# A change to a kernel

A Trainium2 kernel in raw Bass. Each change is traced through the code before it is run; then its result is given, and at the end why.

## The inputs

From the reference program:

~~~python
kernel_name = 'mk_decoder_postln_d1_seqx_r4_331bc4'
~~~

The reference program's inputs, by name, type and shape:

~~~text
x: float32 [16, 112, 1024]
ctx_4096: float32 [16, 375, 1024]
L0_attn_Wqkv: float32 [1024, 768]
L0_attn_bqkv: float32 [768]
L0_attn_Wo: float32 [256, 1024]
L0_attn_bo: float32 [1024]
L0_xattn_Wq: float32 [1024, 1024]
L0_xattn_bq: float32 [1024]
L0_xattn_Wk: float32 [1024, 1024]
L0_xattn_bk: float32 [1024]
L0_ffn_gate_qweight: int32 [128, 2752]
L0_ffn_gate_scales: float32 [8, 2752]
L0_ffn_gate_qzeros: int32 [8, 344]
L0_ffn_gate_g_idx: int32 [1024]
L0_ffn_up_qweight: int32 [128, 2752]
L0_ffn_up_scales: float32 [8, 2752]
L0_ffn_up_qzeros: int32 [8, 344]
L0_ffn_up_g_idx: int32 [1024]
L0_ffn_down_qweight: int32 [344, 1024]
L0_ffn_down_scales: float32 [21, 1024]
L0_ffn_down_qzeros: int32 [21, 128]
L0_ffn_down_g_idx: int32 [2752]
~~~

## The kernel

This version passes the check below. Parts that the changes do not touch are left out, as marked.

~~~python
from contextlib import ExitStack
import numpy as np
import concourse.bass as bass
from concourse import mybir
F32 = mybir.dt.float32
F16 = mybir.dt.float16
BF16 = mybir.dt.bfloat16
I32 = mybir.dt.int32
U32 = mybir.dt.uint32
ALU = mybir.AluOpType
ACT = mybir.ActivationFunctionType
AX = mybir.AxisListType
RMAX = bass.bass_isa.ReduceOp.max
P = 128
EPS = 1e-5
PASSES = ((0, 0), (0, 1), (1, 0))
def decoder_layer(nc, t_in, out):
    x_d, ctx_d = t_in["x"], t_in["ctx_4096"]
    NB, S, D = x_d.shape
# ... lines 20 to 24 left out
    KC = D // P
    HC = HD // P
    GB = 4
    NG = NB // GB
    TG = GB * S
    NT = NB * S
    NI = -(-FF // P)
    FP = NI * P
    LASTC = FF - (NI - 1) * P
    TT = NT // P
    HALF = 512
    CP = [min(P, CTX - c * P) for c in range(-(-CTX // P))]
# ... lines 37 to 43 stand in the diff
    assert NG == 4 and NB % GB == 0 and TG <= 512 and D == 2 * HALF and NI % 2 == 0 and TT % 2 == 0 and KC == 8 and LASTC == P // 2
    assert 4 * GU == 32 and 3 * GD <= 64 and GD <= 32 and FF // 8 * GU == 64 * QZ and GU * FF % P == 0 and FF % 64 == 0
    x1_d = nc.dram_tensor("x1_scratch", (NT, D), F32).ap()
# ... lines 47 to 54 left out
    with ExitStack() as ctx:
# ... lines 56 to 59 left out
        ARENA = 203 * 1024
        arena = sb("arena", [P, ARENA // 4], F32)
        def carve(byte, shape, dt):
            size = {F32: 4, I32: 4, U32: 4, F16: 2, BF16: 2}[dt]
            n = int(np.prod(shape)) * size
            assert byte % 4 == 0 and n % 4 == 0 and byte + n <= ARENA, (byte, n)
            v = arena[:, byte // 4:(byte + n) // 4]
            if dt is not F32:
                v = v.bitcast(dt)
            if len(shape) == 2:
                v = v.rearrange("p (a b) -> p a b", b=shape[1])
            elif len(shape) == 3:
                v = v.rearrange("p (a b c) -> p a b c", b=shape[1], c=shape[2])
            elif len(shape) == 4:
                v = v.rearrange("p (a b c d) -> p a b c d", b=shape[1], c=shape[2], d=shape[3])
            return v
# ... lines 76 to 80 left out
        at_yo = at_xt + KC * TG * 4
        at_gt = at_yo + 2 * D * 4
        at_m = at_gt + KC * TG * 4
# ... lines 84 to 131 left out
        assert at_tmp + 4 * D + 2 * FF <= at_ctxt
# ... lines 133 to 152 left out
        assert at_xb + 2 * sum(NX) + 2 + 2 * FP <= at_tab
        SUMS = KC * NT * 4
        xsum = [carve(at_rest + i * SUMS // 2, [2, KC, NF], F16) for i in range(2)]
# ... lines 156 to 161 stand in the diff
        qw = [[carve(at_f + (s * 2 + m) * 4 * P, [P], U32) for m in range(2)] for s in range(2)]
        at_f += 16 * P
        wbuf_d = carve(at_f, [D], F32)
        at_f += 4 * D
# ... lines 166 to 172 stand in the diff
        h_f = carve(at_f, [TG], F32)
        g_a = [carve(at_f + (1 + i) * TG * 4, [TG], F32) for i in range(2)]
# ... lines 175 to 183 stand in the diff
        wdt = [carve(at_rest + (1 - k) * SUMS // 2, [NWT // 2, 2, D], F16) for k in range(2)]
        wdb = carve(at_x2t + 16 * D, [NI - 2 - NWT, 2, D], F16)
        assert NWT * 4 * D <= SUMS and 16 * D + (NI - 2 - NWT) * 4 * D <= at_tab
# ... lines 187 to 193 left out
        assert NI * 4 * P <= at_rest - at_pair and NI * 4 * P <= OPS * 8 * P * 2
# ... lines 195 to 224 left out
        assert used[0] <= 192, used[0]
# ... lines 226 to 292 left out
        s_tb, TB0 = s_xb, NB
        s_th, TH0 = s_ol, HC * NG
        s_tl, TL0 = s_woh, HC
        s_tt, TT0 = s_xs[0:2], 16 * NG
# ... lines 297 to 312 left out
        def known(n, limit):
            return isinstance(n, int) and n < limit
        def batches(g, has):
            for b in range(GB):
                n = g * GB + b
                yield b, n, (lambda k, b=b: has or b + k < GB)
        def mixed(i):
# ... lines 320 to 325 stand in the diff
            return t, t // 2, p < 2 if mixed(i) else p % 2 == 0
        T = {}
        @block.vector
        def _(dve):
# ... lines 330 to 337 left out
            def norm_stats(y, k, summed, first):
                n = y.shape[0]
                for h in range(2):
                    dve.wait_ge(summed, first + h)
                    dve.bn_stats(st[0:n, 6 * h:6 * h + 6], y[:, h * HALF:(h + 1) * HALF]).then_inc(s_st, 1)
# ... lines 343 to 346 left out
                dve.tensor_scalar(ve[0:n, :], mv[0:n, 1:2], EPS, None, ALU.add).then_inc(s_eps, 1)
            def x1_lo(n, b):
                dve.wait_ge(s_x1h, n + 1)
                dve.scalar_tensor_tensor(x1p[0:S, b % 2, 1, :], yo[0:S, b % 2, :], XS, x1p[0:S, b % 2, 0, :],
                                         ALU.mult, ALU.subtract).then_inc(s_x1l, 1)
            def norm_apply(y, k, done):
                n = y.shape[0]
                dve.wait_ge(s_rstd, k + 1)
                dve.tensor_scalar(y, y, mv[0:n, 0:1], rstd[0:n, :], ALU.subtract, ALU.mult).then_inc(done, 1)
            def x_lo(g, places):
                for k in places:
                    c = KC - 1 - k
                    dve.wait_ge(s_xh, KC * g + k + 1)
                    dve.scalar_tensor_tensor(xtp[:, 1, c, :], bk[xt_bank[k % 4]][:, 0:TG], fx, xtp[:, 0, c, :],
                                             ALU.mult, ALU.subtract).then_inc(s_xl, 1)
# ... lines 362 to 390 left out
            def self_attention(g, more, beside=()):
# ... lines 392 to 411 left out
                for p in range(2):
                    dve.wait_ge(s_v, 2 * g + p + 1)
                    dve.scalar_tensor_tensor(v_sb[0:S, 2 * p:2 * p + 2, :],
                                             bk[4 + p][0:S, :].rearrange("p (b d) -> p b d", b=2), kq[0:S, :],
                                             vb_b[0:S, :].unsqueeze(1).to_broadcast([S, 2, HD]), ALU.mult,
                                             ALU.add).then_inc(s_ve, 1)
                dve.wait_ge(s_pt, g + 1)
                dve.tensor_copy(pt[0:S, :, :], bk[4][0:S, 0:TG].rearrange("p (b k) -> p b k", b=GB)).then_inc(s_pte, 1)
                if more:
                    x_lo(g + 1, range(KC // 2))
                for c in range(HC):
                    dve.wait_ge(s_oh, HC * g + c + 1)
                    dve.scalar_tensor_tensor(otp[:, 1, c, :], bk[3 - c][:, 0:TG], fo, otp[:, 0, c, :], ALU.mult,
                                             ALU.subtract).then_inc(s_ol, 1)
# ... lines 426 to 431 left out
                for b in range(GB):
# ... lines 433 to 437 left out
                    for h in range(2):
                        cols = slice(h * HALF, (h + 1) * HALF)
                        dve.wait_ge(s_w, 2 * n + h + 1)
                        dve.scalar_tensor_tensor(yo[0:S, b % 2, cols], bk[4 + 2 * (b % 2) + h][0:S, :], ko[0:S, :],
                                                 xr[0:S, b % 2, cols], ALU.mult, ALU.add).then_inc(s_y, 1)
# ... lines 443 to 536 left out
            def wo_split():
# ... lines 538 to 544 left out
                for c in range(HC):
                    dve.wait_ge(s_woh, c + 1)
                    dve.scalar_tensor_tensor(wop[:, c, 1, :], wo[:, c, :], fww[:, 1:2], wop[:, c, 0, :], ALU.mult,
                                             ALU.subtract).then_inc(s_wol, 1)
# ... lines 549 to 569 left out
            for k in range(KC):
                c = KC - 1 - k
                dve.wait_ge(s_wph, k + 1)
                dve.scalar_tensor_tensor(wqp[:, c, 1, :], wqkv[:, c, :], fww[:, 0:1], wqp[:, c, 0, :], ALU.mult,
                                         ALU.subtract).then_inc(s_wpl, 1)
# ... lines 575 to 586 left out
            def row_term(n, b):
                dve.wait_ge(s_xr3[b % 2], slot_fills(n, b))
                dve.tensor_tensor_reduce(psum[0:S, 0:D], xr3[0:S, b % 2, :], u_b[0:S, :], 1.0, 0.0,
                                         ALU.mult, ALU.add, rr[0:S, b:b + 1]).then_inc(s_re, 1)
            def softmax_in(n, b):
# ... lines 592 to 596 left out
                dve.tensor_scalar(sp_[0:S, 0:CTX], bk[5][0:S, 0:CTX], il[0:S, b:b + 1], rr[0:S, b:b + 1],
                                  ALU.mult, ALU.add).then_inc(s_le, 1)
# ... lines 599 to 608 left out
            def context_largest(n):
                dve.wait_ge(s_cr, n + 1)
                dve.tensor_reduce(pwc, rows_of_max[0 if known(n, 2) else 1], AX.X, ALU.max).then_inc(s_cf, 1)
# ... lines 612 to 624 left out
            def context_lo(n, b, c):
                dve.wait_ge(s_ch, CC * n + c + 1)
                dve.scalar_tensor_tensor(cxp[b % 2][0:CP[c], c, 1, :], cx[0:CP[c], c, :], fc[0:CP[c], b:b + 1],
                                         cxp[b % 2][0:CP[c], c, 0, :], ALU.mult, ALU.subtract).then_inc(s_cl, 1)
# ... lines 629 to 634 left out
            def add_attended(n, b):
# ... lines 636 to 645 left out
                for h in range(2):
                    cols = slice(h * HALF, (h + 1) * HALF)
                    dve.wait_ge(s_at, 2 * n + h + 1)
                    dve.scalar_tensor_tensor(y[:, cols], bk[6 + h][0:S, :], rc3[0:S, b:b + 1],
                                             xr3[0:S, b % 2, cols], ALU.mult, ALU.add).then_inc(s_y3, 1)
# ... lines 651 to 718 left out
            for c in reversed(range(KC)):
                dve.wait_ge(s_mh, KC - c)
                dve.scalar_tensor_tensor(mp[:, c, 1, :], m32[:, c, :], fm, mp[:, c, 0, :], ALU.mult,
                                         ALU.subtract).then_inc(s_ml, 1)
# ... lines 723 to 749 left out
            def scaled(q, kind, done=None):
                w = wbuf_d if kind == 2 else wf32[:, kind * D:(kind + 1) * D]
# ... lines 752 to 758 left out
                dve.tensor_tensor(w, w.bitcast(U32), zeros, ALU.subtract).then_inc(s_dq, 1)
# ... lines 760 to 764 left out
            def weight_sums(q, j):
                part = [wf32[:, k * HALF:(k + 1) * HALF] for k in range(OPS)]
                g1, g2, u1, u2, s1, s2, s4 = part
                count = CM0 + 3 * (j - NP)
                dve.wait_ge(s_wf, q)
                dve.wait_ge(s_cmb, count + 1)
                dve.tensor_tensor(s1, u1, u2, ALU.add).then_inc(s_cmb, 1)
                dve.tensor_tensor(u1, g1, u1, ALU.subtract)
                dve.wait_ge(s_cmb, count + 2)
                dve.tensor_tensor(s2, s1, g1, ALU.subtract).then_inc(s_cmb, 1)
                dve.wait_ge(s_cmb, count + 3)
                dve.tensor_tensor(s4, g2, s2, ALU.subtract).then_inc(s_wf, 1)
# ... lines 777 to 783 left out
            def hidden_lo(i, p):
# ... lines 785 to 789 left out
                cols = slice(t * TG, (t + 1) * TG)
                dve.tensor_tensor(h_st[0:n, 1, cols], h_f[0:n, :], h_st[0:n, 0, cols], ALU.subtract).then_inc(s_hl, 1)
            def hidden(i, t):
                if is_last(i):
                    dve.wait_ge(s_uo, t + 1)
                else:
# ... lines 796 to 826 stand in the diff
            def product_in(v, k):
                dve.wait_ge(s_pr, PR0 + 7 * v + k)
            def summed(v, k):
                dve.wait_ge(s_ad, AD0 + 7 * v + k)
            def six(v, b, bank):
                dve.wait_ge(s_cp, CP0 + v + 1)
                product_in(v, 2)
                dve.tensor_tensor(g_c, bank[1], g_a[b], ALU.add).then_inc(s_ad, 1)
            def quarters_second(v, b, bank):
                product_in(v, 4)
                summed(v, 1)
                dve.tensor_tensor(g_b, bank[3], g_c, ALU.add).then_inc(s_ad, 1)
                dve.tensor_tensor(g_c, bank[2], g_c, ALU.add).then_inc(s_ad, 1)
                summed(v, 2)
                dve.tensor_tensor(g_d, bank[2], g_b, ALU.add).then_inc(s_ad, 1)
                product_in(v, 5)
                summed(v, 3)
                dve.tensor_tensor(g_c, bank[0], g_c, ALU.add).then_inc(s_ad, 1)
            def gate_first(v, b, bank):
                product_in(v, 6)
                dve.tensor_tensor(g_a[b], bank[1], g_a[b], ALU.add).then_inc(s_ad, 1)
            def up_first(v, b, bank):
                product_in(v, 7)
                summed(v, 2)
# ... lines 851 to 857 stand in the diff
                six(v, 0, bank)
                if not last:
                    masked(q + 1, 1, 1 - s, e + s)
                quarters_second(v, 0, bank)
                if not last:
                    scaled(q + 1, 1, s_cmb)
                gate_first(v, 0, bank)
                summed(v, 4)
                hidden_f32(i, 0, g_d, g_c)
                up_first(v, 0, bank)
                hidden_lo(i, 0)
                summed(v, 7)
                hidden_f32(i, 1, g_b, g_a[0])
                if not last:
                    weight_sums(q + 1, i + 1)
                hidden_lo(i, 1)
                v, bank = v + 1, mixed_banks(s, 1)
                six(v, 1, bank)
                dequant(down_no(i), 2, s, i)
                quarters_second(v, 1, bank)
                gate_first(v, 1, bank)
                summed(v, 4)
                hidden_f32(i, 2, g_d, g_c)
                hidden_lo(i, 2)
                up_first(v, 1, bank)
                summed(v, 7)
                hidden_f32(i, 3, g_b, g_a[1])
                hidden_lo(i, 3)
            dequant(0, 0, 0, 0)
            dequant(1, 1, 0, 0)
# ... lines 888 to 896 stand in the diff
            chunk(NI - 1, 1, NI // 2 - 1, False)
            with dve.Fori(0, TT // 2) as e:
                for s in range(2):
# ... lines 900 to 902 left out
                    for c in range(2):
                        cols = slice(c * HALF, (c + 1) * HALF)
                        dve.wait_ge(s_d, 2 * tile + c + 1)
                        dve.scalar_tensor_tensor(yf[s][:, cols], bk[2 * s + c], inv_d, xf[s][:, cols],
                                                 ALU.mult, ALU.add).then_inc(s_y5, 1)
# ... lines 908 to 910 left out
        def _(pool):
# ... lines 912 to 925 left out
            def add_bo(g, b):
                pool.wait_ge(s_xr[b % 2], 16 * (2 * g + b // 2 + 1))
                pool.tensor_tensor(xr[0:S, b % 2, :], xr[0:S, b % 2, :], bo_b[0:S, :], ALU.add).then_inc(s_xb, 1)
# ... lines 929 to 954 left out
            for k, w in enumerate((KC // 2, KC // 4, KC // 8)):
                pool.wait_ge(s_pv, k + 2)
                pool.tensor_tensor(pc[:, 0:w], pc[:, 0:w], pc[:, w:2 * w], ALU.add).then_inc(s_pv, 1)
            pool.wait_ge(s_pv, 5)
            def m_chunk(e, i):
# ... lines 960 to 963 left out
                for k, w in enumerate((D // 2, D // 4, D // 8)):
                    pool.wait_ge(s_uc, 4 * m + k + 1)
                    to = part[:, 0:w] if w > P else acc_u[:, bass.ds(m * P, P)]
                    pool.tensor_tensor(to, part[:, 0:w], part[:, w:2 * w], ALU.add).then_inc(s_uc, 1)
# ... lines 968 to 971 left out
                pool.tensor_tensor(acc_v, acc_v, part, ALU.add).then_inc(s_pu, 1)
# ... lines 973 to 977 left out
            def g_lo(k, y, q):
                t = slice(q * 2 * S, (q + 1) * 2 * S)
                pool.wait_ge(s_ge, k + 1)
                pool.tensor_tensor(gtp[:, 1, y, t], g_f, gtp[:, 0, y, t], ALU.subtract).then_inc(s_gl, 1)
            def x2_lo(n):
                pool.wait_ge(s_hi, n + 1)
                pool.tensor_tensor(x2p[0:S, 1, :], x2f[0:S, :], x2p[0:S, 0, :], ALU.subtract).then_inc(s_lo, 1)
            def cross_attention(g, more):
                for b, n, has in batches(g, more):
                    if not known(n, 1):
# ... lines 988 to 991 left out
                    if not known(n, 1):
# ... lines 993 to 1000 left out
            with pool.Fori(1, NG - 1) as g:
                cross_attention(g, True)
            cross_attention(NG - 1, False)
            def low_part_of_last(q):
# ... lines 1005 to 1008 left out
                pool.tensor_tensor(wds[1][0:LASTC, 1, :], wbuf_d[0:LASTC, :], wds[1][0:LASTC, 0, :],
                                   ALU.subtract).then_inc(s_wl, 1)
            def low_of_operands(s, lo, hi):
                dst = wgu[s][:, lo * 4:hi * 4, :, :]
                return pool.tensor_tensor(dst[:, :, 1, :], wf32[:, lo * HALF:hi * HALF].rearrange("p (c n) -> p c n", n=P),
                                          dst[:, :, 0, :], ALU.subtract)
            def low_part(q, s, kind, sums=False):
                pool.wait_ge(s_wh, q + 1)
                if kind == 2:
                    ins = pool.tensor_tensor(wds[s][:, 1, :], wbuf_d, wds[s][:, 0, :], ALU.subtract)
# ... lines 1019 to 1026 left out
            inverse_std(2 * NB - 1, S)
            x2_lo(NB - 1)
            def row_sums(p):
# ... lines 1030 to 1060 stand in the diff
            chunk(NI - 1, 1, False)
            with pool.Fori(NLN, NLN + TT) as k:
                inverse_std(k, P)
        @block.scalar
        def _(act):
            act.sem_inc(s_me, 2)
            def x_hi(g, places):
                for k in places:
                    act.wait_ge(s_xt, KC * g + k + 1)
                    act.activation(xtp[:, 0, KC - 1 - k, :], bk[xt_bank[k % 4]][:, 0:TG], ACT.Identity, scale=fx).then_inc(s_xh, 1)
            def x1_hi(n, b, filled):
                act.wait_ge(s_n, n + 1)
                act.wait_ge(s_x1o[b % 2], 16 * filled)
                act.activation(x1p[0:S, b % 2, 0, :], yo[0:S, b % 2, :], ACT.Identity, scale=XS).then_inc(s_x1h, 1)
            def self_attention(g, more):
                act.wait_ge(s_gf, 5 * g + 5)
                for f in range(2 * HC):
                    act.wait_ge(s_qk, 2 * HC * g + f + 1)
                    act.activation(qkt[:, f, :], bk[2 + f % 2][:, 0:TG], ACT.Identity, scale=kq,
                                   bias=bqk[:, f:f + 1]).then_inc(s_qke, 1)
                    if f == 0 and not known(g, 1):
                        x1_hi(g * GB - 1, GB - 1, 2 * g)
                if known(g, 1):
                    act.wait_ge(s_wf1, T["fwo"])
                    for c in range(HC):
                        act.activation(wop[:, c, 0, :], wo[:, c, :], ACT.Identity, scale=fww[:, 1:2]).then_inc(s_woh, 1)
                act.wait_ge(s_nm, g + 1)
                for b in range(GB):
                    act.activation(pr[0:S, b, :], bk[2][0:S, b * S:(b + 1) * S], ACT.Exp, scale=HD ** -0.5,
# ... lines 1090 to 1093 left out
                for c in range(HC):
                    act.wait_ge(s_o, HC * g + c + 1)
                    act.activation(otp[:, 0, c, :], bk[3 - c][:, 0:TG], ACT.Identity, scale=fo).then_inc(s_oh, 1)
# ... lines 1097 to 1103 left out
            for k in range(KC):
# ... lines 1105 to 1107 left out
                act.activation(wqp[:, c, 0, :], wqkv[:, c, :], ACT.Identity, scale=fww[:, 0:1]).then_inc(s_wph, 1)
# ... lines 1109 to 1114 left out
            def m_chunk(e, i, more):
# ... lines 1116 to 1119 left out
                act.activation(m32[:, bass.ds(2 * e + i, 1), :].rearrange("p a b -> p (a b)"),
                               psum[:, i * 1024:(i + 1) * 1024], ACT.Identity).then_inc(s_me, 1)
            def g_out(k, y, q):
                act.wait_ge(s_g, k + 1)
                act.activation(gtp[:, 0, y, q * 2 * S:(q + 1) * 2 * S], bk[2 + y % 2][:, 0:2 * S], ACT.Identity,
                               scale=kg, bias=v2s[:, y:y + 1])
# ... lines 1126 to 1129 left out
            def context_hi(n, b, c):
                if c == 0:
                    act.wait_ge(s_cf, 4 * n + 4)
                act.activation(cxp[b % 2][0:CP[c], c, 0, :], cx[0:CP[c], c, :], ACT.Identity,
                               scale=fc[0:CP[c], b:b + 1]).then_inc(s_ch, 1)
            def x2_hi(n, b):
# ... lines 1136 to 1138 left out
                act.activation(x2f[0:S, :].rearrange("p (c q) -> p c q", c=KC),
                               yo[0:S, b % 2, :].rearrange("p (q c) -> p c q", c=KC), ACT.Identity,
                               scale=XF).then_inc(s_x2f, 1)
# ... lines 1142 to 1144 left out
                act.activation(x2p[0:S, 0, :], x2f[0:S, :], ACT.Identity).then_inc(s_hi, 1)
# ... lines 1146 to 1180 left out
            act.activation(c0[0:S, :], bk[6][0:S, KC:KC + 1], ACT.Identity).then_inc(s_v2e, 1)
            act.wait_ge(s_fs, T["fm"])
            act.wait_ge(s_me, KC + 2)
            for c in reversed(range(KC)):
                if c < KC - 2:
                    act.wait_ge(s_ml, KC - 2 - c)
                act.activation(mp[:, c, 0, :], m32[:, c, :], ACT.Identity, scale=fm).then_inc(s_mh, 1)
# ... lines 1188 to 1198 left out
            with act.Fori(1, NG - 1) as g:
                cross_attention(g, True)
            cross_attention(NG - 1, False)
            def high_of_operands(s, lo, hi):
                return act.activation(wgu[s][:, lo * 4:hi * 4, 0, :],
                                      wf32[:, lo * HALF:hi * HALF].rearrange("p (c n) -> p c n", n=P), ACT.Identity)
            def high_part(q, s, kind, stored=None):
                act.wait_ge(s_wf, q + 1)
                if kind == 2:
                    if stored is not None:
                        act.wait_ge(s_wds[s], WS0 + 16 * stored)
                    act.activation(wds[s][:, 0, :], wbuf_d, ACT.Identity).then_inc(s_wh, 1)
                else:
                    high_of_operands(s, 2 * kind, 2 * kind + 2).then_inc(s_wh, 1)
            def silu(p, gate, n=P):
                act.activation(gate[0:n, :], gate[0:n, :], ACT.Silu, scale=inv_g[0:n, :]).then_inc(s_si, 1)
            def hidden_hi(i, p):
# ... lines 1216 to 1220 left out
                act.activation(h_st[0:n, 0, t * TG:(t + 1) * TG], h_f[0:n, :], ACT.Identity).then_inc(s_hh, 1)
            def hidden(i, t):
                joint = is_last(i)
                n = LASTC if joint else P
                act.wait_ge(s_gp, 4 * (i if i < NP else NP) + t + 1)
                act.wait_ge(s_hf, 4 * i + t + 2)
                act.activation(g_act[0:n, :], bk[t % 2][0:n, 0:TG], ACT.Silu, scale=inv_g[0:n, :]).then_inc(s_si, 1)
# ... lines 1228 to 1240 stand in the diff
                high_of_operands(s, 2, 4).then_inc(s_wh, 1)
            def chunk(i, s, more):
                q = 3 * i + 2
# ... lines 1244 to 1273 stand in the diff
                act.wait_ge(s_ad, AD0 + 7 * v + 5)
                silu(0, g_c)
                act.wait_ge(s_ad, AD0 + 7 * v + 6)
                silu(1, g_a[0])
                hidden_hi(i, 0)
                hidden_hi(i, 1)
                v = v + 1
                first_copied(i, v, 1, mixed_banks(s, 1))
                if not last:
                    high_sums(q + 1, 1 - s)
                high_part(down_no(i), s, 2, e)
                act.wait_ge(s_ad, AD0 + 7 * v + 5)
                silu(2, g_c)
                act.wait_ge(s_ad, AD0 + 7 * v + 6)
                silu(3, g_a[1])
                hidden_hi(i, 2)
                hidden_hi(i, 3)
            for m in range(2):
                high_part(m, 0, m)
# ... lines 1293 to 1299 stand in the diff
            chunk(NI - 1, 1, False)
        @block.tensor
        def _(pe):
# ... lines 1303 to 1313 left out
            def product(out, pairs, last=None):
# ... lines 1315 to 1318 left out
            def self_attention(g, more):
                pe.wait_ge(s_xl, KC * (g + 1))
                if known(g, 1):
                    for c in reversed(range(KC)):
                        pe.wait_ge(s_wpl, KC - c)
                        for f in range(2):
                            for w, a in PASSES:
                                mm = pe.matmul(bk[2 + f][:, 0:TG], wqp[:, c, w, f * P:(f + 1) * P], xtp[:, a, c, :],
# ... lines 1327 to 1330 left out
                for f in range(2 if known(g, 1) else 0, 2 * HC):
                    if f >= 2:
                        pe.wait_ge(s_qke, 2 * HC * g + f - 1)
                    product(bk[2 + f % 2][:, 0:TG], [(wqp[:, c, w, f * P:(f + 1) * P], xtp[:, a, c, :])
# ... lines 1335 to 1339 left out
                if not known(g, 1):
# ... lines 1341 to 1421 left out
            def g_chunk(k):
                pair, y = divmod(k, KC)
                pe.wait_ge(s_ge, k - 1)
                pe.wait_ge(s_x1t[pair], 32)
# ... lines 1426 to 1504 left out
            def gather_down(q, i):
                pe.wait_ge(s_sc, 16 * (i + 1))
                free_banks(q)
                for h in range(2):
                    for k, base in enumerate((2048, 3072)):
                        rows_ = slice(64 * k, 64 * k + 64)
                        mm = pe.matmul(psum[:, base + h * HALF:base + (h + 1) * HALF], selc[rows_, :],
                                       tab_d[rows_, h * HALF:(h + 1) * HALF], start=True, stop=True)
                mm.then_inc(s_ga, 1)
            def chunk(i, s, e, more):
                pe.wait_ge(s_wl, max(3 * i, 1))
                joint = is_last(i)
                for t in range(4):
                    cols = slice(t * TG, (t + 1) * TG)
# ... lines 1519 to 1521 left out
                    for m, done in ((0, s_gp), (1, s_up))[:1 if joint else 2]:
                        if t == 0 and m == 1:
                            pe.wait_ge(s_wl, max(3 * i, 1) + 1)
                        product(bk[2 * m + t % 2][:, 0:TG],
# ... lines 1526 to 1534 left out
            def rows_operand(name, a, c, b):
                cols = slice(b * TG, (b + 1) * TG)
                if name in ("X11", "X21", "X22"):
                    k, t = "12".index(name[1]), "12".index(name[2])
                    return x2t[:, a, k * KC // 2 + c, t * NF + b * TG:t * NF + (b + 1) * TG]
                i, k = dict(T2=(0, 0), T4=(0, 1), T1=(1, 0), T3=(1, 1))[name]
                return xsum[i][:, a, k * KC // 2 + c, cols]
            def seventh(out, s, weights, rows_, b):
                at = 4 * WEIGHTS[weights]
# ... lines 1544 to 1550 stand in the diff
                    if b == 0:
                        pe.wait_ge(s_wl, 3 * i)
                    else:
                        for k in range(2):
                            pe.wait_ge(s_tt[k], TT0 + 8 * NB)
                    pe.wait_ge(s_ad, AD0 + 7 * v - 5)
                    seventh(bank[0], s, "G1", "X11", b)
                    if b == 0:
                        if last:
                            gather_last(3 * i + 2, 1 - s, e + s)
                        else:
                            gather_gu(3 * i + 2, 0, 1 - s, e + s)
                        pe.wait_ge(s_wl, 3 * i + 1)
                    pe.wait_ge(s_ad, AD0 + 7 * v - 2)
                    seventh(bank[1], s, "S2", "T2", b)
                    if b == 1:
                        gather_down(down_no(i), i)
                    pe.wait_ge(s_ad, AD0 + 7 * v - 1)
                    seventh(bank[2], s, "S1", "T1", b)
                    pe.wait_ge(s_ad, AD0 + 7 * v)
                    seventh(bank[3], s, "S3", "T3", b)
                    if b == 0 and not last:
                        gather_gu(3 * i + 3, 1, 1 - s, e + s)
                    pe.wait_ge(s_cp, CP0 + v + 1)
                    seventh(bank[0], s, "S4", "X22", b)
                    pe.wait_ge(s_ad, AD0 + 7 * v + 1)
                    seventh(bank[1], s, "G2", "X21", b)
                    pe.wait_ge(s_ad, AD0 + 7 * v + 4)
                    seventh(bank[2], s, "U2", "T4", b)
# ... lines 1580 to 1584 left out
            pe.wait_ge(s_x2t, 16 * (NB - GB))
            for i in range(NP):
                chunk(i, i % 2, i // 2, True)
# ... lines 1588 to 1594 stand in the diff
            chunk(NI - 1, 1, NI // 2 - 1, False)
            pe.wait_ge(s_h0, 32)
            def down_tile(tile, s, e):
                if known(tile, 2) and s == 1:
                    pe.wait_ge(s_ht[1], 16)
                elif not known(tile, 2):
                    pe.wait_ge(s_ht[s], 16 * (e + s))
                for c in range(2):
                    if known(tile, 2):
# ... lines 1604 to 1606 left out
                    cols = slice(c * HALF, (c + 1) * HALF)
                    for i in range(NI):
                        for k, (lo, hi) in enumerate(WD_GROUPS):
                            if known(tile, 1) and c == 0 and i == lo:
                                pe.wait_ge(s_wdl[k], WL0 + 16)
                        if known(tile, 1) and c == 0 and i == NI - 1:
# ... lines 1613 to 1622 left out
            with pe.Fori(1, TT // 2) as e:
# ... lines 1624 to 1626 left out
        def _(sp):
# ... lines 1628 to 1758 left out
            def cross_attention(g, more):
                for b, n, has in batches(g, more):
# ... lines 1761 to 1767 left out
                    if has(1):
                        if not known(n, 1):
# ... lines 1770 to 1779 left out
                    if not known(n, 1):
# ... lines 1781 to 1784 left out
                    if known(n, 3):
# ... lines 1786 to 1797 left out
            with sp.Fori(1, NG - 1) as g:
# ... lines 1799 to 1811 left out
                             wds[s].rearrange("p l d -> p (l d)")).then_inc(s_wds[s], 16)
            def load_wd(k):
                lo, hi = WD_GROUPS[k]
# ... lines 1815 to 1828 stand in the diff
                    of = h_st[:, l, u * NT // 2:(u + 1) * NT // 2].rearrange("p (t c) -> p t c", c=P)
                    to = h_d[half, :, bass.ds(i, 1), l, :].rearrange("t p o c -> p t (o c)")
# ... lines 1831 to 1833 left out
            def chunk(i, s, w_down, w_next):
# ... lines 1835 to 1837 left out
                sp.wait_ge(s_wl, parts)
                if 1 <= i < NI - 1:
                    store_wd(i - 1, 1 - s)
# ... lines 1841 to 1851 stand in the diff
                    sp.wait_ge(s_pr, PR0 + 14 * (NI - 1 - NP) - 3)
                    load_wd(0)
                    load_first_tile()
                for u in range(2):
# ... lines 1856 to 1865 stand in the diff
                        load_wd(1)
                        sp.wait_ge(s_pr, PR0 + 14 * (NI - 1 - NP))
                        for k in range(2, 4):
                            load_wd(k)
            def mixed_chunk(i, s, w_next):
                parts = 3 * i + 2
                sp.wait_ge(s_wf, parts)
                sp.wait_ge(s_wh, parts)
                sp.wait_ge(s_wl, parts)
                sp.sem_inc(s_due, 1)
                store_wd(i - 1, 1 - s)
                load_down(i, P)
                if w_next:
                    load_chunk(i + 2, s, w_next)
                for u, p in ((1, 2), (0, 3)):
                    sp.wait_ge(s_hh, 4 * i + p + 2)
                    sp.wait_ge(s_hl, 4 * i + p + 2)
                    sp.sem_inc(s_due, 1)
                    store_h(i, u)
            store_x2(NB - 1, (NB - 1) % 2)
            load_x2t(NB - 1)
            for i in range(2):
# ... lines 1888 to 1898 stand in the diff
            mixed_chunk(NI - 3, 1, LASTC)
            mixed_chunk(NI - 2, 0, 0)
            chunk(NI - 1, 1, LASTC, 0)
            sp.wait_ge(s_gp, 4 * (NP + 1))
# ... lines 1903 to 1925 left out
            with sp.Fori(0, TT // 2 - 1) as e:
# ... lines 1927 to 1950 left out
~~~

## The check

Each version is built for the chip and then run in the instruction-level simulator with its race detector on. The run must end, and the outputs must be finite and agree with the reference within bounds. A version can fail by a data race, a semaphore race, a deadlock, NaN or inf, wrong values, a read of memory that it has not written, or a refusal by the build. The simulator fills memory that was never written with NaN and refuses most reads of bytes that still belong to an earlier tile.

## Change 1, to the kernel above

~~~diff
--- before.py
+++ after.py
@@ -37,7 +37,7 @@
     CC = len(CP)
     XS = 1024.0
     XF = 256.0
-    NP = 4
+    NP = 3
     NF = NT // 2
     OPS = 7
     QZ = GU * FF // 8 // 64
@@ -156,6 +156,7 @@
         at_f = at_rest + SUMS
         wgu = [None, None]
         wgu[0] = carve(at_f, [4 * OPS, 2, P], F16)
+        at_spare = at_f + 8 * D
         at_f += OPS * 8 * P * 2
         wf32 = carve(at_f, [OPS * HALF], F32)
         at_f += OPS * HALF * 4
@@ -166,7 +167,6 @@
         h_st = carve(at_f, [2, NT], F16)
         at_f += NT * 4
         wgu[1] = carve(at_f, [4 * OPS, 2, P], F16)
-        at_spare = at_f + 8 * D
         at_f += OPS * 8 * P * 2
         wds = [carve(at_f + i * 4 * D, [2, D], F16) for i in range(2)]
         at_f += 8 * D
@@ -175,9 +175,10 @@
         g_b, g_c, g_d = [carve(at_f + (3 + i) * TG * 4, [TG], F32) for i in range(3)]
         g_act = g_a[0]
         up_c = wf32[:, D:D + TG]
-        assert at_f + 6 * TG * 4 <= ARENA
+        assert at_f + 6 * TG * 4 <= ARENA and at_f + 2 * TG * 4 <= ARENA - 4 * D
         at_pair = at_tab + 28 * P + 2 * D
         xab = [carve(at_pair + i * 4 * D, [D], F32) for i in range(2)]
+        tsum = [wf32[:, 4 * HALF:4 * HALF + D], carve(ARENA - 4 * D, [D], F32)]
         xabp = [carve(at_spare, [2, D], F16), carve(at_pair + 8 * D, [2, D], F16)]
         assert at_pair + 12 * D <= at_rest
         NWT = 14
@@ -320,6 +321,9 @@
             return not isinstance(i, int) or NP <= i < NI - 1
         def mixed_banks(s, b):
             return [bk[(2 * s + 3 * b + k) % 4][:, 0:TG] for k in range(4)]
+        NPAIR = NB // 2
+        def pair(i, k):
+            return [3 * i + k] if i < NP and 3 * i + k < NPAIR else []
         MIXED_ORDER = (2, 0, 3, 1)
         def half_of(p, i):
             t = MIXED_ORDER[p] if mixed(i) else p
@@ -796,31 +800,32 @@
                     dve.wait_ge(s_up, 4 * i + t + 1)
                 hidden_f32(i, t, up_c if is_last(i) else bk[2 + t % 2][:, 0:TG], g_act)
                 hidden_lo(i, t)
-            def sum_lo(p, i):
-                dve.wait_ge(s_th, TH0 + 2 * p + 2 - i)
-                dve.scalar_tensor_tensor(xabp[i][0:S, 1, :].rearrange("p (c q) -> p c q", c=KC),
-                                         xab[i][0:S, :].rearrange("p (q c) -> p c q", c=KC), XF,
-                                         xabp[i][0:S, 0, :].rearrange("p (c q) -> p c q", c=KC),
-                                         ALU.mult, ALU.subtract).then_inc(s_tl, 1)
+            def sum_lo(p):
+                for i in (1, 0):
+                    dve.wait_ge(s_th, TH0 + 2 * p + 2 - i)
+                    dve.scalar_tensor_tensor(xabp[i][0:S, 1, :], tsum[i][0:S, :], XF, xabp[i][0:S, 0, :],
+                                             ALU.mult, ALU.subtract).then_inc(s_tl, 1)
             def chunk(i, s, e, more):
                 q = 3 * i + 2
-                if 1 <= i < NP:
-                    for k in (1, 0):
-                        sum_lo(2 * i - 1, k)
                 hidden(i, 0)
                 if more:
                     dequant(q, 0, 1 - s, e + s)
+                for p in pair(i, 0):
+                    sum_lo(p)
                 hidden(i, 1)
                 if more:
                     masked(q + 1, 1, 1 - s, e + s)
                     scaled(q + 1, 1, s_cmb if mixed(i + 1) else None)
-                    if mixed(i + 1):
-                        weight_sums(q + 1, i + 1)
-                    for k in (1, 0):
-                        sum_lo(2 * i, k)
+                for p in pair(i, 1):
+                    sum_lo(p)
+                if more and mixed(i + 1):
+                    dve.wait_ge(s_tl, TL0 + 2 * NPAIR)
+                    weight_sums(q + 1, i + 1)
                 hidden(i, 2)
                 if not is_last(i):
                     dequant(down_no(i), 2, s, i)
+                for p in pair(i, 2):
+                    sum_lo(p)
                 hidden(i, 3)
                 if is_last(i):
                     dequant(down_no(i), 2, s, i)
@@ -851,7 +856,7 @@
                 dve.tensor_tensor(g_b, bank[2], g_b, ALU.add).then_inc(s_ad, 1)
             def mixed_chunk(i, s, e):
                 q = 3 * i + 2
-                last = known(i, NI)
+                last = known(i, NI) and i == NI - 2
                 v = 2 * (i - NP)
                 bank = mixed_banks(s, 0)
                 dequant(q, 0, 1 - s, e + s)
@@ -888,9 +893,8 @@
             normalise(NB - 1, (NB - 1) % 2)
             for i in range(NP):
                 chunk(i, i % 2, i // 2, True)
-            for k in (1, 0):
-                sum_lo(2 * NP - 1, k)
-            with dve.Fori(NP // 2, NI // 2 - 1) as e:
+            mixed_chunk(NP, NP % 2, NP // 2)
+            with dve.Fori((NP + 1) // 2, NI // 2 - 1) as e:
                 for s in range(2):
                     mixed_chunk(2 * e + s, s, e)
             mixed_chunk(NI - 2, 0, NI // 2 - 1)
@@ -1030,31 +1034,40 @@
                 (one1, one2), (two1, two2) = [
                     [x[0:S, :].rearrange("p (q c) -> p q c", c=KC)[:, :, h * KC // 2:(h + 1) * KC // 2] for h in range(2)]
                     for x in xab]
+                three, one, minus_four, two = [tsum[k][0:S, h * HALF:(h + 1) * HALF].rearrange("p (c q) -> p q c", q=P)
+                                               for k, h in ((1, 1), (1, 0), (0, 1), (0, 0))]
                 pool.wait_ge(s_tx, TX0 + 32 * (p + 1))
-                pool.tensor_tensor(two2, two2, two1, ALU.subtract).then_inc(s_tb, 1)
-                pool.tensor_tensor(two1, two1, one1, ALU.subtract).then_inc(s_tb, 1)
-                pool.wait_ge(s_tb, TB0 + 4 * p + 2)
-                pool.tensor_tensor(one1, two2, one1, ALU.add).then_inc(s_tb, 1)
+                pool.wait_ge(s_tl, TL0 + 2 * p)
+                pool.tensor_tensor(three, two2, two1, ALU.subtract).then_inc(s_tb, 1)
+                pool.tensor_tensor(one, two1, one1, ALU.subtract).then_inc(s_tb, 1)
+                pool.wait_ge(s_tb, TB0 + 4 * p + 1)
+                pool.tensor_tensor(two, three, one1, ALU.add).then_inc(s_tb, 1)
                 pool.wait_ge(s_tb, TB0 + 4 * p + 3)
-                pool.tensor_tensor(one2, one2, one1, ALU.subtract).then_inc(s_tb, 1)
+                pool.tensor_tensor(minus_four, one2, two, ALU.subtract).then_inc(s_tb, 1)
             def chunk(i, s, more):
+                for p in pair(i, 0):
+                    row_sums(p)
                 if more:
-                    row_sums(2 * i)
                     low_part(3 * i + 2, 1 - s, 0)
+                for p in pair(i, 1):
+                    row_sums(p)
+                if more:
                     low_part(3 * i + 3, 1 - s, 1, mixed(i + 1))
-                    row_sums(2 * i + 1)
+                for p in pair(i, 2):
+                    row_sums(p)
                 if is_last(i):
                     low_part_of_last(down_no(i))
                 else:
                     low_part(down_no(i), s, 2)
             def mixed_chunk(i, s):
                 low_part(3 * i + 2, 1 - s, 0)
-                if not known(i, NI):
+                if not (known(i, NI) and i == NI - 2):
                     low_part(3 * i + 3, 1 - s, 1, True)
                 low_part(down_no(i), s, 2)
             for i in range(NP):
                 chunk(i, i % 2, True)
-            with pool.Fori(NP // 2, NI // 2 - 1) as e:
+            mixed_chunk(NP, NP % 2)
+            with pool.Fori((NP + 1) // 2, NI // 2 - 1) as e:
                 for s in range(2):
                     mixed_chunk(2 * e + s, s)
             mixed_chunk(NI - 2, 0)
@@ -1228,13 +1241,12 @@
                 if joint:
                     act.activation(up_c[0:n, :], bk[t % 2][P - n:P, 0:TG], ACT.Identity).then_inc(s_uo, 1)
                 hidden_hi(i, t)
-            def sum_hi(p, i):
-                act.wait_ge(s_tb, TB0 + 4 * p + 4 - 2 * i)
-                if p:
-                    act.wait_ge(s_tt[i], TT0 + 16 * p)
-                act.activation(xabp[i][0:S, 0, :].rearrange("p (c q) -> p c q", c=KC),
-                               xab[i][0:S, :].rearrange("p (q c) -> p c q", c=KC), ACT.Identity,
-                               scale=XF).then_inc(s_th, 1)
+            def sum_hi(p):
+                for i in (1, 0):
+                    act.wait_ge(s_tb, TB0 + 4 * p + 4 - 2 * i)
+                    if p:
+                        act.wait_ge(s_tt[i], TT0 + 16 * p)
+                    act.activation(xabp[i][0:S, 0, :], tsum[i][0:S, :], ACT.Identity, scale=XF).then_inc(s_th, 1)
             def high_sums(q, s):
                 act.wait_ge(s_wf, q + 1)
                 high_of_operands(s, 4, OPS)
@@ -1244,30 +1256,30 @@
                 hidden(i, 0)
                 if more:
                     high_part(q, 1 - s, 0)
+                for p in pair(i, 0):
+                    sum_hi(p)
                 hidden(i, 1)
-                if more:
-                    for k in (1, 0):
-                        sum_hi(2 * i, k)
-                    if mixed(i + 1):
-                        high_sums(q + 1, 1 - s)
-                    else:
-                        high_part(q + 1, 1 - s, 1)
+                if more and not mixed(i + 1):
+                    high_part(q + 1, 1 - s, 1)
+                for p in pair(i, 1):
+                    sum_hi(p)
+                if more and mixed(i + 1):
+                    high_sums(q + 1, 1 - s)
                 hidden(i, 2)
                 if not is_last(i):
                     high_part(down_no(i), s, 2, i // 2 if i > 1 else None)
+                for p in pair(i, 2):
+                    sum_hi(p)
                 hidden(i, 3)
                 if is_last(i):
                     high_part(down_no(i), s, 2, i // 2)
-                else:
-                    for k in (1, 0):
-                        sum_hi(2 * i + 1, k)
             def first_copied(i, v, b, bank):
                 act.wait_ge(s_pr, PR0 + 7 * v + 1)
                 act.wait_ge(s_hf, 4 * i + 2 * b)
                 act.activation(g_a[b], bank[0], ACT.Identity).then_inc(s_cp, 1)
             def mixed_chunk(i, s, e):
                 q = 3 * i + 2
-                last = known(i, NI)
+                last = known(i, NI) and i == NI - 2
                 v = 2 * (i - NP)
                 first_copied(i, v, 0, mixed_banks(s, 0))
                 high_part(q, 1 - s, 0)
@@ -1293,7 +1305,8 @@
             x2_hi(NB - 1, 1)
             for i in range(NP):
                 chunk(i, i % 2, True)
-            with act.Fori(NP // 2, NI // 2 - 1) as e:
+            mixed_chunk(NP, NP % 2, NP // 2)
+            with act.Fori((NP + 1) // 2, NI // 2 - 1) as e:
                 for s in range(2):
                     mixed_chunk(2 * e + s, s, e)
             mixed_chunk(NI - 2, 0, NI // 2 - 1)
@@ -1544,7 +1557,7 @@
                 product(out, [(wgu[s][:, at + c, w, :], rows_operand(rows_, a, c, b))
                               for c in range(KC // 2) for w, a in PASSES]).then_inc(s_pr, 1)
             def mixed_chunk(i, s, e):
-                last = known(i, NI)
+                last = known(i, NI) and i == NI - 2
                 for b in range(2):
                     v = 2 * (i - NP) + b
                     bank = mixed_banks(s, b)
@@ -1588,7 +1601,8 @@
             pe.wait_ge(s_hf, 4 * NP + 2)
             for i in range(2):
                 pe.wait_ge(s_tt[i], TT0 + 4 * NB)
-            with pe.Fori(NP // 2, NI // 2 - 1) as e:
+            mixed_chunk(NP, NP % 2, NP // 2)
+            with pe.Fori((NP + 1) // 2, NI // 2 - 1) as e:
                 for s in range(2):
                     mixed_chunk(2 * e + s, s, e)
             mixed_chunk(NI - 2, 0, NI // 2 - 1)
@@ -1815,14 +1829,18 @@
                 sp.dma_start(wd_in(lo, hi).rearrange("p i l d -> p i (l d)"),
                              wd_d[lo:hi].rearrange("i p x -> p i x")).then_inc(s_wdl[k], 16)
             def load_pair(p):
-                if p:
-                    sp.wait_ge(s_tl, TL0 + 2 * p)
+                sp.wait_ge(s_tb, TB0 + 4 * p)
                 for i in range(2):
                     sp.dma_start(xab[i][0:S, :], rows(x2_d, p + i * NB // 2)).then_inc(s_tx, 16)
-            def load_sums(p, i):
-                sp.wait_ge(s_tl, TL0 + 2 * p + 2 - i)
-                sp.dma_start_transpose(xsum[i].rearrange("p l k t -> p (l k) t")[:, :, p * S:(p + 1) * S],
-                                       xabp[i][0:S, :, :].rearrange("p l d -> p (l d)")).then_inc(s_tt[i], 16)
+            def load_sums(p):
+                for i in (1, 0):
+                    sp.wait_ge(s_tl, TL0 + 2 * p + 2 - i)
+                    sp.dma_start_transpose(xsum[i].rearrange("p l k t -> p (l k) t")[:, :, p * S:(p + 1) * S],
+                                           xabp[i][0:S, :, :].rearrange("p l d -> p (l d)")).then_inc(s_tt[i], 16)
+            def next_pair(p):
+                if p + 1 < NPAIR:
+                    load_pair(p + 1)
+                load_sums(p)
             def store_h(i, u):
                 half = slice(u * TT // 2, (u + 1) * TT // 2)
                 for l in range(2):
@@ -1841,11 +1859,8 @@
                 load_down(i, w_down)
                 if w_next:
                     load_chunk(i + 2, s, w_next)
-                if i < NP:
-                    load_pair(2 * i)
-                    if i:
-                        for k in (1, 0):
-                            load_sums(2 * i - 1, k)
+                for p in pair(i, 0):
+                    next_pair(p)
                 if is_last(i):
                     for k in range(2):
                         sp.wait_ge(s_wds[k], WS0 + 16 * (NI // 2 - 1))
@@ -1856,10 +1871,10 @@
                     sp.wait_ge(s_hh, 4 * i + 2 * u + 3)
                     sp.wait_ge(s_hl, 4 * i + 2 * u + 3)
                     store_h(i, u)
-                    if u == 0 and i < NP:
-                        load_pair(2 * i + 1)
-                        for k in (1, 0):
-                            load_sums(2 * i, k)
+                    if u == 0:
+                        for k in range(1, 3):
+                            for p in pair(i, k):
+                                next_pair(p)
                     if u == 0 and is_last(i):
                         sp.wait_ge(s_ho[0], 32 * (NI + 1))
                         sp.dma_start(ht[0][:, NI - 1, 0], h_d[0, :, NI - 1, 0]).then_inc(s_h0, 16)
@@ -1888,11 +1903,11 @@
                 sp.wait_ge(s_yout[i], 16 * (NB + 1))
             sp.wait_ge(s_selo, 16)
             sp.wait_ge(s_x2t, 16 * NB)
+            load_pair(0)
             for i in range(NP):
                 chunk(i, i % 2, P, P)
-            for k in (1, 0):
-                load_sums(2 * NP - 1, k)
-            with sp.Fori(NP // 2, NI // 2 - 2) as e:
+            mixed_chunk(NP, NP % 2, P)
+            with sp.Fori((NP + 1) // 2, NI // 2 - 2) as e:
                 for s in range(2):
                     mixed_chunk(2 * e + s, s, P)
             mixed_chunk(NI - 4, 0, P)
~~~

### Trace

1. The hunks in order.
   - `NP` goes 4 to 3.
   - `at_spare` moves from `wgu[1]` to `wgu[0]`.
   - A new `tsum` pair is carved: `wf32` columns 2048..3071, and the last 4 KiB of the arena.
   - `pair(i, k)` is new.
   - DVE: `sum_lo` reads `tsum`. Sums take three places per chunk. A wait on `s_tl` precedes `weight_sums`. `last` is redefined, and chunk NP is peeled.
   - Pool: `row_sums` writes `tsum`, with waits on `s_tl` and `s_tb`. Order and peel change.
   - ACT: `sum_hi` reads `tsum`, is reordered, and the chunk is peeled.
   - PE: `last` and the peel.
   - SP: `load_pair` waits on `s_tb`. `next_pair` is new, an initial `load_pair(0)` is added, and the chunk is peeled.

2. Sizes. `NG == 4` and `GB = 4` give NB = 16, so NPAIR = 8. `NWT * 4 * D <= SUMS` reads 57344 <= 512·S, so S >= 112. With TG <= 512, TT even and NT a whole number of tiles of P, S is 112 or 128 and TG is 448 or 512. The new assert needs 8·TG + 4096 bytes above `at_f`, at most 8192. The old assert already gave 24·TG, at least 10752. The assert holds.

3. Are all pairs covered once? i=0: 0,1,2. i=1: 3,4,5. i=2: 6,7, and 8 is rejected by `< NPAIR`. DVE, Pool, ACT and SP call the same `pair`, so all eight are handled.

4. Does `tsum` carry the right values? The old code made two2-two1, then two1-one1, then one1 = two2+one1, then one2-one1. The new names map k,h = (1,1), (1,0), (0,0), (0,1) to the same four results. The halves hold c = 0..3 and 4..7, laid out "(c q)" with q=128. The old `xabp` view was also "(c q)", so a flat copy is equivalent. Each view is [S,128,4] in SBUF, which Pool may access. All D columns of S rows are written before ACT reads: `sum_hi(1)` waits 4p+2 and `sum_hi(0)` waits 4p+4.

5. Is `pool.wait_ge(s_tb, TB0 + 4 * p + 1)` too low, since the old wait was +2? The add reads `three` (increment 1) and `one1`, and writes `two` in `tsum[0]`. The second subtract only reads `one1` and writes `tsum[1]`, so there is no hazard with it. Each Pool core runs its instructions in order, so increment 1 belongs to `three`. The last subtract waits 4p+3 for `two`. Closed.

6. Overwrites across pairs. Pool rewriting `tsum` waits `s_tl` TL0+2p, DVE's two increments of pair p-1. DVE itself waited `s_th`, so ACT had read. At p=0 the value is HC, already given by the `s_woh` increments. `xab` is reloaded after `s_tb` TB0+4p, which is all four Pool operations of pair p-1. `xabp[i]` is rewritten after `s_tt[i]` reaches TT0+16p, the full count of the earlier transpose. This also keeps two transposes into one `s_tt[i]` from being in flight together. `s_tx`: the loads of p+1 issue after `row_sums(p)`, which waited for 32(p+1), so increments do not mix.

7. Does SP deadlock? In chunk 0, `load_pair(0)` is ahead. Pool does `row_sums(0)`. SP `next_pair(0)` loads pair 1, then waits for `sum_lo(0)`, which DVE reaches after `hidden(0,0)` and `dequant(2)`. The weights it needs were loaded by earlier SP steps. Only afterwards does SP wait for `s_hl` of hidden 1, which follows `sum_lo(0)` on DVE.
   - After `store_h`, `next_pair(1)` waits `row_sums(1)`. Pool reaches it after `low_part(2)`, and ACT has done that high part.
   - `next_pair(2)` waits `row_sums(2)` after `low_part(3)`. Then it waits `sum_lo(2)`, after `hidden(0,2)` and the down dequant, whose load was issued at `load_down(i)`.
   - `hidden(0,3)` follows `sum_lo(2)`, and SP's u=1 wait follows that too. ACT places `sum_hi(2)` before `hidden(0,3)` likewise.
   - In chunk 2, pair 6 loads pair 7, and pair 7 loads none. No cycle appears.

8. `tsum[0]` against `wf32`. Kinds 0 and 1 use columns 0..2047. `s1` and `s2` of `weight_sums` are parts 4 and 5, columns 2048..3071, exactly `tsum[0]`. In chunk 2, `sum_lo(7)` precedes it and `dve.wait_ge(s_tl, TL0 + 2 * NPAIR)` = +16 is its completion. ACT's reads precede through `s_th`. ACT's `high_sums` waits `s_wf`. Pool's `row_sums(7)` stands before the low part with sums. This overlap is ordered.

9. `tsum[1]` against the g buffers. It starts at or above `at_f + 2*TG*4`, so `h_f` and `g_act` are clear, while `g_a[1]` through `g_d` may overlap. DVE writes `g_c` after `sum_lo(7)`. ACT writes `g_a[1]` in `first_copied` with `s_hf` >= 14, after all twelve plain hiddens (offset 2). Ordered.

10. `xabp[0]` in `wgu[0]`. Offset 8192, length 4096, is operands 4 and 5. Chunk 2 has s=0 and fills `wgu[1]`; mixed chunk 3 has s=1 and fills `wgu[0]`. Its `high_sums` follows `first_copied` for v=1, which needs PE's product 8. PE waited `TT0 + 8 * NB` = 128 = 8 transposes on both semaphores before that. The move matches the parity.

11. First mixed chunk on PE. The wait TT0+64 covers pairs 0..3, columns 0..TG-1, the b=0 columns. `s_hf` >= 4·3+2 = 14 frees banks 0..3 whatever the rotation: s=1 starts at bk[2]. `first_copied(3, 0)` waits only `s_hf` 12, but its `s_pr` wait follows PE's 14. Closed.

12. Loop indices. Peeled i=3, s=1, e=1 equals 2e+s. `Fori(2, NI//2-1)` covers 4..NI-3, then NI-2. SP covers 3, 4..NI-5, NI-4, NI-3, NI-2. With an integer i=3, the old `known(i, NI)` would be true; the added `i == NI - 2` corrects it in DVE, Pool, ACT and PE. `s_wds[1]` >= WS0+16·1 is the store of chunk 1. `weight_sums` at j=3 uses CM0+0, and each mixed feed adds three, in step.

13. Earlier owners of the arena tail, and of `xab` now that `load_pair(0)` precedes chunk 0's waits. SP waits `s_x2t` 16·NB, `s_yout` and `s_tb` first, so cross attention is behind. The carves that could alias the tail are left out. Pool's first `tsum` write follows `s_tx`, hence the same chain.

14. Weighing. No printed line leaves a fault. The riskiest access is `tsum[0]` under `weight_sums`, closed by the wait on TL0+2·NPAIR; next is `xabp[0]` in `wgu[0]`, closed by PE's wait for TT0+8·NB. What remains is the unprinted layout. The forecast is that the version passes.

Verdict before the run: it passes the check (chance of passing: 84 in 100).

### Result

The version passed the check. It also gave the right result on a Trainium2 chip.

## Why change 1 passed

A near version failed with a data race:

~~~text
RaceCondition: Single-core race (core 0)
WRITE(arena) without proper synchronization with prior op READ(arena) that updates xs_in0 to 192, but this WRITE only waited on xs_in0 >= 176. The prior op is SDMA packets on HWDGE queue of SP (qSPDynamicHW) engines 0,1,2,3,4,5,6,7,8,9,10,11,12,13,14,15 (#386 on engine 0).
Prior Instruction I-11303 :  SP DmaTransposeAnt wait:S[wo_hi_ready]>=18 out=[dt.float16@arena_set+38416:[[103936, 128], [896, 16], [1, 112]]] in=[dt.float16@arena_set+91392:[[103936, 112], [1, 2048]]] tile_src_rows=16 tile_src_cols=128  update:S[xs_in0]+=16
[cut]
~~~

From that version to this one:

~~~diff
--- before.py
+++ after.py
@@ -157,4 +157,5 @@
         wgu = [None, None]
         wgu[0] = carve(at_f, [4 * OPS, 2, P], F16)
+        at_spare = at_f + 8 * D
         at_f += OPS * 8 * P * 2
         wf32 = carve(at_f, [OPS * HALF], F32)
@@ -167,5 +168,4 @@
         at_f += NT * 4
         wgu[1] = carve(at_f, [4 * OPS, 2, P], F16)
-        at_spare = at_f + 8 * D
         at_f += OPS * 8 * P * 2
         wds = [carve(at_f + i * 4 * D, [2, D], F16) for i in range(2)]
~~~

The version holds because `xabp[0]` moved with the parity of the chunk that first fills the operands for the sums. In the new layout `at_spare` is 8192 bytes into `wgu[0]`, so `xabp[0]`'s 4096 bytes are operands 4 and 5 there.

With `NP = 3`, plain chunk 2 has s = 0, and its `high_sums(q + 1, 1 - s)` fills operands 4 to 6 of `wgu[1]`. The near version still had `xabp[0]` in `wgu[1]`. Its message shows the last transpose of `xabp[0]`: the wait 18 is `TL0 + 2 * p + 2 - i` with p = 7, i = 0, and 192 is `TT0` (64) plus 8 × 16. The later write had only 176, which is what `sum_hi` waits for at p = 7 (64 + 112). The printed message does not name the writer; it is likely ACT's `high_sums`, which adds no wait on `s_tt`.

Now `wgu[0]` gets these operands first in mixed chunk 3. There `high_sums` follows `first_copied` for v = 1, hence product 8, before which PE ran `pe.wait_ge(s_tt[k], TT0 + 8 * NB)`, that is 192. In the kernel before the change, `NP = 4` made chunk 3 the last plain one and chunk 4 fill `wgu[1]`, so the same PE wait protected it.

The rule comes from the message, and the Trainium skill's DMA page agrees: only the full increment shows that a DMA is finished.

The trace in hindsight. The forecast was right, and step 10 decided it with the real cause: the parity of the fill and the PE wait. One figure there is false: "`TT0 + 8 * NB` = 128". `TT0` is `16 * NG` = 64, so the sum is 192, as the message prints; 128 is only the part for eight transposes. The conclusion stands.

Step 14 ranked `tsum[0]` first and this place second; the near run shows that the `xabp[0]` placement was the one that broke. Step 13 left the earlier owners of the arena tail to carves that are not printed. The clean run settles that for the simulator, and the separate chip run gave right values. Step 2 allowed S = 112 or 128; the message's access patterns show 112.

To carry over. When a change shifts the chunk at which a double-buffered area starts to be used in full, check which buffer the scratch borrowed from it lies in, and that the first overwrite waits for the full count of the last DMA that reads the scratch.
